# A change to a kernel

A Trainium2 kernel in Tile for eight cores. Each change is traced through the code before it is run; then its result is given, and at the end why.

## The inputs

From the reference program:

~~~python
kernel_name = 'mk_seq_postln_d1_jaxref_r8_f66fdf'
~~~

The reference program's inputs, by name, type and shape, before any split over the cores:

~~~text
L0_attn_x: bfloat16 [1, 2048, 128]
L0_attn_Wq: bfloat16 [128, 128]
L0_attn_bq: bfloat16 [128]
L0_attn_Wk: bfloat16 [128, 128]
L0_attn_bk: bfloat16 [128]
L0_attn_Wv: bfloat16 [128, 128]
L0_attn_bv: bfloat16 [128]
L0_attn_Wo: bfloat16 [128, 128]
L0_attn_bo: bfloat16 [128]
L0_ffn_router_w: bfloat16 [8, 128]
L0_ffn_expert_gate: bfloat16 [8, 128, 256]
L0_ffn_expert_up: bfloat16 [8, 128, 256]
L0_ffn_expert_down: bfloat16 [8, 256, 128]
L0_ffn_shared_gate: bfloat16 [128, 256]
L0_ffn_shared_up: bfloat16 [128, 256]
L0_ffn_shared_down: bfloat16 [256, 128]
~~~

## The kernel

This version passes the check below. Lines that stand in the diff are not repeated here, as marked.

~~~python
from concourse import mybir, bass
import contextlib
BF = mybir.dt.bfloat16
F32 = mybir.dt.float32
ACTF = mybir.ActivationFunctionType
OP = mybir.AluOpType
AX = mybir.AxisListType
PSUM = bass.MemoryType.PSUM
ET = mybir.EngineType
def input_shard_spec():
    return {}
def kernel(tc, ins, outs):
    nc = tc.nc
    x = ins["L0_attn_x"][0]
    out = outs[0][0]
# ... lines 16 to 28 stand in the diff
        ident = cst.tile([128, 128], BF, name="ident")
        nc.gpsimd.affine_select(out=ident[:], in_=ones[:], pattern=[[-1, 128]], compare_op=OP.is_equal,
                                fill=0.0, base=0, channel_multiplier=1)
        hm16 = cst.tile([128, 16], F32, name="hm16")
        nc.gpsimd.memset(hm16[:], 1.0)
        nc.gpsimd.affine_select(out=hm16[:], in_=hm16[:], pattern=[[-8, 16]], compare_op=OP.is_ge,
                                fill=0.0, base=0, channel_multiplier=1)
        nc.gpsimd.affine_select(out=hm16[:], in_=hm16[:], pattern=[[8, 16]], compare_op=OP.is_ge,
                                fill=0.0, base=7, channel_multiplier=-1)
        cm = cst.tile([128, 4, 128], BF, name="cm")
        nc.gpsimd.memset(cm[:], 0.0)
        nc.gpsimd.affine_select(out=cm[:], in_=cm[:], pattern=[[0, 4], [1, 128]], compare_op=OP.is_ge,
                                fill=-1.0e38, base=0, channel_multiplier=-1)
        xd = cst.tile([128, 9, 128], BF, name="xd")
        xs = cst.tile([128, 8, 128], BF, name="xs")
        wraw = cst.tile([128, 4, 128], BF, name="wraw")
        bcol = cst.tile([128, 4], BF, name="bcol")
        with tc.manual_schedule(engines={ET.SP, ET.Activation}):
            nc.scalar.dma_start(out=wraw[:, 0, :], in_=ins["L0_attn_Wq"][:, :])
            nc.scalar.dma_start(out=wraw[:, 1, :], in_=ins["L0_attn_Wk"][:, :])
            nc.scalar.dma_start(out=bcol[:, 0:1], in_=ins["L0_attn_bq"].rearrange("(p o) -> p o", o=1))
            nc.scalar.dma_start(out=bcol[:, 1:2], in_=ins["L0_attn_bk"].rearrange("(p o) -> p o", o=1))
# ... lines 51 to 62 stand in the diff
            nc.sync.dma_start(out=bor[:], in_=ins["L0_attn_bo"].rearrange("(o f) -> o f", o=1))
            nc.sync.dma_start(out=bcol[:, 2:3], in_=ins["L0_attn_bv"].rearrange("(p o) -> p o", o=1))
            nc.sync.dma_start(out=bcol[:, 3:4], in_=ins["L0_attn_bo"].rearrange("(p o) -> p o", o=1))
            GU = cst.tile([128, 9, 512], BF, name="GU")
            DN = cst.tile([128, 9, 2, 128], BF, name="DN")
            nc.sync.dma_start(out=GU[:, 0:8, 0:256], in_=ins["L0_ffn_expert_gate"].rearrange("e d f -> d e f"))
            nc.sync.dma_start(out=GU[:, 0:8, 256:512], in_=ins["L0_ffn_expert_up"].rearrange("e d f -> d e f"))
            nc.sync.dma_start(out=GU[:, 8, 0:256], in_=ins["L0_ffn_shared_gate"][:, :])
            nc.sync.dma_start(out=GU[:, 8, 256:512], in_=ins["L0_ffn_shared_up"][:, :])
            nc.sync.dma_start(out=DN[:, 0:8], in_=ins["L0_ffn_expert_down"].rearrange("e (p t) d -> p e t d", t=2))
            nc.sync.dma_start(out=DN[:, 8], in_=ins["L0_ffn_shared_down"].rearrange("(p t) d -> p t d", t=2))
        with tc.manual_schedule(engines={ET.PE, ET.Activation, ET.DVE, ET.Pool}):
            strip = cst.tile([128, 17], F32, name="strip")
            nc.vector.memset(strip[:, 0:8], 1.0)
# ... lines 77 to 89 stand in the diff
            nc.gpsimd.memset(mhalf[:], -0.5)
            iota8 = cst.tile([128, 8], F32, name="iota8")
            nc.gpsimd.iota(iota8[:], [[1, 8]], base=0, channel_multiplier=0, allow_small_or_imprecise_dtypes=True)
            nc.gpsimd.memset(vs[:, :, :, 8:9], 1.0)
            nc.gpsimd.tensor_copy(out=va[:, :, :, 8], in_=am[:].unsqueeze(2).broadcast_to([128, 9, 16]))
# ... lines 95 to 132 stand in the diff
                for i, s_ in enumerate(srcs):
                    nc.tensor.matmul(p[:, i].rearrange("p h d -> p (h d)"), s_, wT[:, 2, :], start=True, stop=True)
                for dst, m in outs_:
                    if m is None:
                        nc.vector.tensor_copy(out=dst, in_=p[:])
# ... lines 138 to 152 stand in the diff
                make_v([xdT[:, 0, :]], [(va[:, 0:1, :, 0:8], None)])
            def v_b():
                make_v([xdT[:, 8, :]], [(va[:, 8:9, :, 9:17], None)])
# ... lines 156 to 168 stand in the diff
            R1 = cst.tile([128, 136], BF, name="R1")
            R2 = cst.tile([128, 136], BF, name="R2")
            R4 = cst.tile([128, 8], BF, name="R4")
            R5 = cst.tile([1, 2, 136], BF, name="R5")
            def hilo(src, hi, lo, tmpname):
# ... lines 174 to 179 stand in the diff
                nc.vector.tensor_copy(out=wof[:], in_=pw[:])
                sm = cst.tile([128, 1], F32, name="wosum")
                nc.vector.tensor_reduce(out=sm[:], in_=wof[:], axis=AX.X, op=OP.add)
                nc.vector.tensor_scalar(out=sm[:], in0=sm[:], scalar1=1.0 / 128.0, scalar2=None, op0=OP.mult)
                nc.vector.tensor_scalar(out=wof[:], in0=wof[:], scalar1=sm[:, 0:1], scalar2=None, op0=OP.subtract)
                hilo(wof[:], R1[:, 0:128], R2[:, 0:128], "wo")
            rc = cst.tile([8, 128], F32, name="rc")
            rch = cst.tile([8, 2, 128], BF, name="rch")
            def prep_r1():
                sm = cst.tile([8, 1], F32, name="rsum")
                nc.vector.tensor_reduce(out=sm[:], in_=rw[:], axis=AX.X, op=OP.add)
                nc.vector.tensor_scalar(out=sm[:], in0=sm[:], scalar1=1.0 / 128.0, scalar2=None, op0=OP.mult)
                nc.vector.tensor_scalar(out=rc[:], in0=rw[:], scalar1=sm[:, 0:1], scalar2=None, op0=OP.subtract)
                hilo(rc[:], rch[:, 0, :], rch[:, 1, :], "r")
                sb = cst.tile([1, 1], F32, name="bsum")
                nc.vector.tensor_reduce(out=sb[:], in_=bor[:], axis=AX.X, op=OP.add)
                nc.vector.tensor_scalar(out=sb[:], in0=sb[:], scalar1=1.0 / 128.0, scalar2=None, op0=OP.mult)
                bf = cst.tile([1, 128], F32, name="bof")
                nc.vector.tensor_scalar(out=bf[:], in0=bor[:], scalar1=sb[:, 0:1], scalar2=None, op0=OP.subtract)
                hilo(bf[:], R5[:, 0, 0:128], R5[:, 1, 0:128], "b")
            def prep_r2():
                pr = ps_m.tile([128, 2, 8], BF, name="pr", tag="m")
                for i in range(2):
                    nc.tensor.transpose(out=pr[:, i, :], in_=rch[:, i, :], identity=ident[0:8, 0:8])
                nc.vector.tensor_copy(out=R3[:, 128:136], in_=pr[:, 0, :])
                nc.vector.tensor_copy(out=R4[:], in_=pr[:, 1, :])
            def prep_r3():
                pw = ps_m.tile([128, 16], F32, name="pwr", tag="m")
                nc.tensor.matmul(pw[:, 0:8], wraw[:, 3, :], R3[:, 128:136], start=True, stop=False)
                nc.tensor.matmul(pw[:, 0:8], wraw[:, 3, :], R4[:], start=False, stop=True)
                pb = ps_m.tile([1, 8], F32, name="pbr", tag="m")
                nc.tensor.matmul(pb[:], bcol[:, 3:4], R3[:, 128:136], start=True, stop=False)
                nc.tensor.matmul(pb[:], bcol[:, 3:4], R4[:], start=False, stop=True)
                wr = cst.tile([128, 8], F32, name="wr")
                nc.vector.tensor_copy(out=wr[:], in_=pw[:, 0:8])
                hilo(wr[:], R1[:, 128:136], R2[:, 128:136], "wr")
# ... lines 216 to 441 stand in the diff
            (recv,) = cc.sems
            cc.remote_dma_broadcast_einops(every[:].rearrange("p r a f -> p r (a f)"), ysend[:].rearrange("p a f -> p (a f)"),
                                           remote_sem=recv, repeat="R p f -> S p R f")
            cc.wait_inc(recv, 16, acquire=[every[:]])
        ov = out.rearrange("(n p) f -> p n f", p=128)
        nc.sync.dma_start(out=ov[:, 8:16, :], in_=every[:, :, 1, :])
        for r in range(8):
            eng = nc.scalar if r % 2 else nc.sync
            eng.dma_start(out=ov[:, 7 - r, :], in_=every[:, r, 0, :])
~~~

## The check

Each version is built for the chip and then run in the instruction-level simulator with its race detector on. The run must end, and the outputs must be finite and agree with the reference within bounds. A version can fail by a data race, a semaphore race, a deadlock, NaN or inf, wrong values, a read of memory that it has not written, or a refusal by the build. The simulator fills memory that was never written with NaN and refuses most reads of bytes that still belong to an earlier tile. Tile gives a tile its slot at its first write; tiles of one tag take their slots in the order in which the code first writes them, while other ready work may be reordered; a deadlock over slots is found when the kernel is built.

## Change 1, to the kernel above

~~~diff
--- before.py
+++ after.py
@@ -16,13 +16,14 @@
     SC = 1.0 / (8.0 ** 0.5)
     pid = nc.sync.partition_id()
     pidv = nc.vector.partition_id()
+    pidt = nc.tensor.partition_id()
     es = contextlib.ExitStack()
     with es:
         cst = es.enter_context(tc.tile_pool(name="cst", bufs=1))
         wk = es.enter_context(tc.tile_pool(name="wk", bufs=2))
         pp = es.enter_context(tc.tile_pool(name="pp", bufs=4))
         ps_s = es.enter_context(tc.tile_pool(name="ps_s", bufs=2, space=PSUM))
-        ps_m = es.enter_context(tc.tile_pool(name="ps_m", bufs=2, space=PSUM))
+        ps_m = es.enter_context(tc.tile_pool(name="ps_m", bufs=3, space=PSUM))
         ps_a = es.enter_context(tc.tile_pool(name="ps_a", bufs=1, space=PSUM))
         ones = cst.tile([128, 128], BF, name="ones")
         nc.gpsimd.memset(ones[:], 1.0)
@@ -51,12 +52,12 @@
             nc.scalar.dma_start(out=wraw[:, 2, :], in_=ins["L0_attn_Wv"][:, :])
             nc.sync.dma_start(out=xd[:, 0, :], in_=x[bass.ds((7 - pid) * 128, 128), :])
             nc.sync.dma_start(out=xd[:, 8, :], in_=x[bass.ds((8 + pid) * 128, 128), :])
+            nc.scalar.dma_start(out=wraw[:, 3, :], in_=ins["L0_attn_Wo"][:, :])
             nc.scalar.dma_start(out=xs[:], in_=x[0:1024, :].rearrange("(p j) f -> p j f", p=128))
             for s in range(1, 8):
                 off = ((s - 1) + ((s + pid) // 8) * (1 + pid)) * 128
                 off = nc.sync.snap(off, min_val=0, max_val=1920)
                 nc.sync.dma_start(out=xd[:, s, :], in_=x[bass.ds(off, 128), :])
-            nc.sync.dma_start(out=wraw[:, 3, :], in_=ins["L0_attn_Wo"][:, :])
             rw = cst.tile([8, 128], BF, name="rw")
             nc.sync.dma_start(out=rw[:], in_=ins["L0_ffn_router_w"][:, :])
             bor = cst.tile([1, 128], BF, name="bor")
@@ -77,13 +78,15 @@
             nc.vector.memset(strip[:, 8:17], 0.0)
             am = cst.tile([128, 9], F32, name="am")
             bm = cst.tile([128, 9], F32, name="bm")
-            hm = cst.tile([128, 4], F32, name="hm")
             va = cst.tile([128, 9, 16, 18], BF, name="va")
             vs = cst.tile([128, 8, 16, 9], BF, name="vs")
-            bcf = cst.tile([128, 2], F32, name="bcf")
+            bcf = cst.tile([128, 3], F32, name="bcf")
+            dum = cst.tile([128, 512], BF, name="dum")
+            nc.vector.memset(dum[:], 0.0)
             nc.vector.tensor_copy(out=am[:], in_=strip[:, bass.ds(pidv, 9)])
             nc.vector.tensor_scalar(out=bm[:], in0=am[:], scalar1=-1.0, scalar2=1.0, op0=OP.mult, op1=OP.add)
-            nc.vector.tensor_reduce(out=hm[:], in_=hm16[:].rearrange("p (g h) -> p h g", g=4), axis=AX.X, op=OP.add)
+            hmx = cst.tile([128, 16, 128], BF, name="hmx")
+            nc.vector.tensor_copy(out=hmx[:], in_=hm16[:].unsqueeze(2).broadcast_to([128, 16, 128]))
             warm = cst.tile([128, 1], F32, name="warm")
             nc.scalar.activation(out=warm[:], in_=hm16[:, 0:1], func=ACTF.Exp)
             mhalf = cst.tile([128, 1], F32, name="mhalf")
@@ -95,38 +98,41 @@
             nc.gpsimd.tensor_copy(out=va[:, :, :, 17], in_=bm[:].unsqueeze(2).broadcast_to([128, 9, 16]))
             R3 = cst.tile([128, 136], BF, name="R3")
             nc.gpsimd.tensor_scalar(out=R3[:, 0:128], in0=ident[:], scalar1=-1.0 / 128.0, scalar2=1.0, op0=OP.add, op1=OP.mult)
+            id4 = cst.tile([128, 128, 4], BF, name="id4")
+            nc.gpsimd.tensor_copy(out=id4[:], in_=ident[:].unsqueeze(2).broadcast_to([128, 128, 4]))
             wT = cst.tile([128, 3, 128], BF, name="wT")
             xdT = cst.tile([128, 9, 128], BF, name="xdT")
             xsT = cst.tile([128, 8, 128], BF, name="xsT")
             kts = cst.tile([128, 8, 128], BF, name="kts")
-            ktA = cst.tile([128, 9, 128], BF, name="ktA")
-            ktB = cst.tile([128, 9, 128], BF, name="ktB")
-            bdq = cst.tile([128, 2, 4, 128], BF, name="bdq")
+            ktd = cst.tile([128, 9, 128], BF, name="ktd")
+            bdq = cst.tile([128, 2, 16, 128], BF, name="bdq")
+            qb = cst.tile([128, 2, 128], BF, name="qb")
+            sels = {s_: nc.tensor.snap((s_ + pidt) // 8, min_val=0, max_val=1) for s_ in range(1, 8)}
+            def dummy(n, w=512):
+                for _ in range(n):
+                    pz = ps_m.tile([128, 512], F32, name="pz", tag="m")
+                    nc.tensor.matmul(pz[:, 0:w], dum[:, 0:128], dum[:, 0:w], start=True, stop=True)
             def transposes(dst, srcs):
                 n = len(srcs)
                 pt = ps_m.tile([128, n, 128], BF, name="pt", tag="m")
                 for i, s_ in enumerate(srcs):
                     nc.tensor.transpose(out=pt[:, i, :], in_=s_, identity=ident[:])
                 nc.vector.tensor_copy(out=dst, in_=pt[:])
-            def make_q(which, slot):
+            def q_proj(which, slot):
                 p = ps_m.tile([128, 128], F32, name="pq", tag="m")
                 nc.tensor.matmul(p[:], wT[:, 0, :], xdT[:, slot, :], start=True, stop=True)
-                nc.vector.scalar_tensor_tensor(out=bdq[:, which], in0=p[:].unsqueeze(1).broadcast_to([128, 4, 128]),
-                                               scalar=bcf[:, 0:1], in1=hm[:].unsqueeze(2).broadcast_to([128, 4, 128]),
-                                               op0=OP.add, op1=OP.mult)
+                nc.vector.tensor_scalar(out=qb[:, which, :], in0=p[:], scalar1=bcf[:, 0:1], scalar2=None, op0=OP.add)
+            def q_bd(which, lo, hi):
+                nc.vector.tensor_tensor(out=bdq[:, which, lo:hi, :], in0=qb[:, which, :].unsqueeze(1).broadcast_to([128, hi - lo, 128]),
+                                        in1=hmx[:, lo:hi, :], op=OP.mult)
             def make_k1(slot, dst):
                 p = ps_m.tile([128, 128], F32, name="pk1", tag="m")
                 nc.tensor.matmul(p[:], wT[:, 1, :], xdT[:, slot, :], start=True, stop=True)
                 nc.scalar.activation(out=dst, in_=p[:], func=ACTF.Identity, bias=bcf[:, 1:2])
-            def make_k(src, n, outs_):
+            def make_k(src, n, dst):
                 p = ps_m.tile([128, n, 128], F32, name="pk", tag="m")
                 nc.tensor.matmul(p[:].rearrange("p n t -> p (n t)"), wT[:, 1, :], src.rearrange("p n t -> p (n t)"), start=True, stop=True)
-                for dst, m in outs_:
-                    if m is None:
-                        nc.vector.tensor_scalar(out=dst, in0=p[:], scalar1=bcf[:, 1:2], scalar2=None, op0=OP.add)
-                    else:
-                        nc.vector.scalar_tensor_tensor(out=dst, in0=p[:], scalar=bcf[:, 1:2],
-                                                       in1=m.unsqueeze(2).broadcast_to([128, n, 128]), op0=OP.add, op1=OP.mult)
+                nc.vector.tensor_scalar(out=dst, in0=p[:], scalar1=bcf[:, 1:2], scalar2=None, op0=OP.add)
             def make_v(srcs, outs_):
                 n = len(srcs)
                 p = ps_m.tile([128, n, 16, 8], F32, name="pv", tag="m")
@@ -138,15 +144,22 @@
                     else:
                         nc.vector.tensor_tensor(out=dst, in0=p[:], in1=m.unsqueeze(2).unsqueeze(3).broadcast_to([128, n, 16, 8]), op=OP.mult)
             def head():
+                dummy(6)
                 transposes(wT[:, 0:2, :], [wraw[:, 0, :], wraw[:, 1, :]])
-                nc.vector.tensor_copy(out=bcf[:], in_=bcol[:, 0:2])
+                nc.vector.tensor_copy(out=bcf[:, 0:2], in_=bcol[:, 0:2])
                 transposes(xdT[:, 0:1, :], [xd[:, 0, :]])
-                make_q(0, 0)
-                make_k1(0, ktA[:, 0, :])
+                q_proj(0, 0)
+                make_k1(0, ktd[:, 0, :])
+                q_bd(0, 0, 4)
+                q_bd(0, 4, 8)
+                q_bd(0, 8, 16)
             def head_b():
                 transposes(xdT[:, 8:9, :], [xd[:, 8, :]])
-                make_q(1, 8)
-                make_k1(8, ktB[:, 8, :])
+                q_proj(1, 8)
+                make_k1(8, ktd[:, 8, :])
+                q_bd(1, 0, 8)
+            def bd2():
+                q_bd(1, 8, 16)
             def wv():
                 transposes(wT[:, 2:3, :], [wraw[:, 2, :]])
             def v_a():
@@ -156,13 +169,13 @@
             def st_t(lo, hi):
                 return lambda: transposes(xsT[:, lo:hi, :], [xs[:, s, :] for s in range(lo, hi)])
             def st_k(lo, hi):
-                return lambda: make_k(xsT[:, lo:hi, :], hi - lo, [(kts[:, lo:hi, :], None)])
+                return lambda: make_k(xsT[:, lo:hi, :], hi - lo, kts[:, lo:hi, :])
             def st_v(lo, hi):
                 return lambda: make_v([xsT[:, s, :] for s in range(lo, hi)], [(vs[:, lo:hi, :, 0:8], None)])
             def mx_t(lo, hi):
                 return lambda: transposes(xdT[:, lo:hi, :], [xd[:, s, :] for s in range(lo, hi)])
             def mx_k(lo, hi):
-                return lambda: make_k(xdT[:, lo:hi, :], hi - lo, [(ktA[:, lo:hi, :], am[:, lo:hi]), (ktB[:, lo:hi, :], bm[:, lo:hi])])
+                return lambda: make_k(xdT[:, lo:hi, :], hi - lo, ktd[:, lo:hi, :])
             def mx_v(lo, hi):
                 return lambda: make_v([xdT[:, s, :] for s in range(lo, hi)],
                                       [(va[:, lo:hi, :, 0:8], am[:, lo:hi]), (va[:, lo:hi, :, 9:17], bm[:, lo:hi])])
@@ -174,6 +187,7 @@
                 nc.vector.tensor_copy(out=hi, in_=src)
                 nc.vector.tensor_tensor(out=lo, in0=src, in1=hi, op=OP.subtract)
             def prep_wo():
+                nc.vector.tensor_copy(out=bcf[:, 2:3], in_=bcol[:, 2:3])
                 pw = ps_m.tile([128, 128], BF, name="pw", tag="m")
                 nc.tensor.transpose(out=pw[:], in_=wraw[:, 3, :], identity=ident[:])
                 wof = cst.tile([128, 128], F32, name="wof")
@@ -216,226 +230,265 @@
                 br = cst.tile([1, 8], F32, name="br")
                 nc.vector.tensor_copy(out=br[:], in_=pb[:])
                 hilo(br[:], R5[:, 0, 128:136], R5[:, 1, 128:136], "br")
-            accM = ps_a.tile([128, 16, 18], F32, name="accM")
-            accB = ps_a.tile([128, 16, 9], F32, name="accB")
+            acc = ps_a.tile([128, 16, 18], F32, name="acc")
             ysend = cst.tile([128, 2, 128], BF, name="ysend")
             units = []
-            def add_slot(qk, vaug, acc, first=False, last=False, diag=False):
+            def add_slot(qs, kt, vaug, cols, first=False, last=False, diag=False):
                 for u in range(2):
-                    units.append((qk, vaug, acc, first, last, diag, u))
-            add_slot([(0, ktA[:, 0, :])], va[:, 0, :, 0:9], accM[:, :, 0:9], first=True, diag=True)
-            add_slot([(1, ktB[:, 8, :])], va[:, 8, :, 9:18], accB, first=True, diag=True)
-            for s in (0, 1):
-                add_slot([(1, kts[:, s, :])], vs[:, s], accB)
+                    units.append((qs, kt, vaug, cols, first, last, diag, u))
+            add_slot(0, ktd[:, 0, :], va[:, 0, :, 0:9], slice(0, 9), first=True, diag=True)
+            add_slot(1, ktd[:, 8, :], va[:, 8, :, 9:18], slice(9, 18), diag=True)
             for s in range(1, 8):
-                add_slot([(0, ktA[:, s, :]), (1, ktB[:, s, :])], va[:, s], accM, last=(s == 7))
-            for s in range(2, 8):
-                add_slot([(1, kts[:, s, :])], vs[:, s], accB, last=(s == 7))
+                add_slot(bass.ds(sels[s], 1), ktd[:, s, :], va[:, s], slice(0, 18))
+            for s in range(8):
+                add_slot(1, kts[:, s, :], vs[:, s], slice(9, 18), last=(s == 7))
             NU = len(units)
             sps, pts = {}, {}
             def QK(i):
-                qk, vaug, acc, first, last, diag, u = units[i]
+                qs, kt, vaug, cols, first, last, diag, u = units[i]
                 sp = ps_s.tile([128, 2, 512], F32, name="sp", tag="s")
                 sps[i] = sp
                 if diag:
                     for gg in range(2):
                         nc.tensor.matmul(sp[:, gg, :], ident[:], cm[:].rearrange("p h q -> p (h q)"), start=True, stop=False,
                                          skip_group_check=True)
-                for k, (wq, kt) in enumerate(qk):
-                    for gg in range(2):
-                        g = 2 * u + gg
-                        r = slice(32 * g, 32 * g + 32)
-                        nc.tensor.matmul(sp[:, gg, :], kt[r, :], bdq[r, wq].rearrange("p h q -> p (h q)"),
-                                         start=(k == 0 and not diag), stop=(k == len(qk) - 1), skip_group_check=True)
+                for gg in range(2):
+                    h0 = 8 * u + 4 * gg
+                    if isinstance(qs, int):
+                        rhs = bdq[:, qs, h0:h0 + 4, :].rearrange("p h q -> p (h q)")
+                    else:
+                        rhs = bdq[:, qs, h0:h0 + 4, :].rearrange("p o h q -> p (o h q)")
+                    nc.tensor.matmul(sp[:, gg, :], kt, rhs, start=not diag, stop=True, skip_group_check=True)
             def EXP(i):
                 pt = pp.tile([128, 8, 128], BF, name="pt_", tag="p")
                 pts[i] = pt
                 nc.scalar.activation(out=pt[:].rearrange("p h q -> p (h q)"), in_=sps.pop(i)[:].rearrange("p g c -> p (g c)"),
                                      func=ACTF.Exp, scale=SC)
             def PV(i):
-                qk, vaug, acc, first, last, diag, u = units[i]
+                qs, kt, vaug, cols, first, last, diag, u = units[i]
                 pt = pts.pop(i)
                 for h in range(8):
                     H = 8 * u + h
-                    nc.tensor.matmul(acc[:, H, :], pt[:, h, :], vaug[:, H, :],
+                    nc.tensor.matmul(acc[:, H, cols], pt[:, h, :], vaug[:, H, :],
                                      start=(first and H == 0), stop=(last and H == 15), skip_group_check=True)
-            def tail(which, fin):
-                T = {}
+            class Tail:
+                pass
+            def mk_tail(which):
+                T = Tail()
                 slot_x = 0 if which == 0 else 8
-                def small(name, w=1):
-                    return wk.tile([128, w], F32, name=name)
-                def rstd(src_var, nm):
+                last = which == 1
+                def small(name, w=1, dt=F32):
+                    return wk.tile([128, w], dt, name=name)
+                def rstd(var, nm):
                     ve = small("ve" + nm)
-                    nc.gpsimd.tensor_scalar(out=ve[:], in0=src_var, scalar1=1e-5, scalar2=1.0, op0=OP.add, op1=OP.mult)
+                    nc.vector.tensor_scalar(out=ve[:], in0=var, scalar1=1e-5, scalar2=None, op0=OP.add)
                     rs = small("rs" + nm)
                     nc.gpsimd.tensor_tensor(out=rs[:], in0=ve[:], in1=mhalf[:], op=OP.pow)
                     return rs
-                def t0():
-                    num = T["num"] = fin()
+                def norm():
+                    num = acc[:, :, 9 * which:9 * which + 9]
                     rin = small("rin", 16)
                     nc.vector.reciprocal(out=rin[:], in_=num[:, :, 8])
-                    at = T["at"] = wk.tile([128, 16, 8], BF, name="at")
-                    nc.vector.tensor_tensor(out=at[:], in0=num[:, :, 0:8], in1=rin[:].unsqueeze(2).broadcast_to([128, 16, 8]), op=OP.mult)
-                def t1():
+                    T.at = wk.tile([128, 16, 8], BF, name="at")
+                    nc.vector.tensor_tensor(out=T.at[:], in0=num[:, :, 0:8], in1=rin[:].unsqueeze(2).broadcast_to([128, 16, 8]), op=OP.mult)
+                def att_t():
                     pT = ps_m.tile([128, 128], BF, name="pT", tag="m")
-                    nc.tensor.transpose(out=pT[:], in_=T["at"][:].rearrange("p h d -> p (h d)"), identity=ident[:])
-                    atT = T["atT"] = wk.tile([128, 128], BF, name="atT")
-                    nc.vector.tensor_scalar(out=atT[:], in0=pT[:], scalar1=bcol_f[:, 0:1], scalar2=None, op0=OP.add)
-                def t2():
-                    py = T["py"] = ps_m.tile([128, 136], F32, name="py", tag="m")
-                    nc.tensor.matmul(py[:], xdT[:, slot_x, :], R3[:], start=True, stop=False, skip_group_check=True)
-                    nc.tensor.matmul(py[:, 128:136], xdT[:, slot_x, :], R4[:], start=False, stop=False, skip_group_check=True)
+                    nc.tensor.transpose(out=pT[:], in_=T.at[:].rearrange("p h d -> p (h d)"), identity=ident[:])
+                    T.atT = wk.tile([128, 128], BF, name="atT")
+                    nc.vector.tensor_scalar(out=T.atT[:], in0=pT[:], scalar1=bcf[:, 2:3], scalar2=None, op0=OP.add)
+                def pre():
+                    T.py = ps_m.tile([128, 136], F32, name="py", tag="m")
+                    nc.tensor.matmul(T.py[:], xdT[:, slot_x, :], R3[:], start=True, stop=False, skip_group_check=True)
+                    nc.tensor.matmul(T.py[:, 128:136], xdT[:, slot_x, :], R4[:], start=False, stop=False, skip_group_check=True)
                     for i in range(2):
-                        nc.tensor.matmul(py[:], ones[0:1, :], R5[:, i, :], start=False, stop=False, skip_group_check=True)
-                    nc.tensor.matmul(py[:], T["atT"][:], R1[:], start=False, stop=False, skip_group_check=True)
-                    nc.tensor.matmul(py[:], T["atT"][:], R2[:], start=False, stop=True, skip_group_check=True)
-                    mx = T["mx"] = small("mx", 8)
-                    nc.vector.max(out=mx[:], in_=py[:, 128:136])
+                        nc.tensor.matmul(T.py[:], ones[0:1, :], R5[:, i, :], start=False, stop=False, skip_group_check=True)
+                def proj():
+                    nc.tensor.matmul(T.py[:], T.atT[:], R1[:], start=False, stop=False, skip_group_check=True)
+                    nc.tensor.matmul(T.py[:], T.atT[:], R2[:], start=False, stop=True, skip_group_check=True)
+                def yb():
+                    T.yb = wk.tile([128, 128], BF, name="yb")
+                    if last:
+                        nc.scalar.copy(out=T.yb[:], in_=T.py[:, 0:128])
+                    else:
+                        nc.vector.tensor_copy(out=T.yb[:], in_=T.py[:, 0:128])
+                def route():
+                    T.mx = small("mx", 8)
+                    nc.vector.max(out=T.mx[:], in_=T.py[:, 128:136])
                     ix = wk.tile([128, 8], mybir.dt.uint32, name="ix")
-                    nc.vector.max_index(out=ix[:], in_max=mx[:], in_values=py[:, 128:136])
-                    yb = T["yb"] = wk.tile([128, 128], BF, name="yb")
-                    nc.vector.tensor_copy(out=yb[:], in_=py[:, 0:128])
-                    ixf = small("ixf")
-                    nc.vector.tensor_copy(out=ixf[:], in_=ix[:, 0:1])
-                    oh = small("oh", 8)
-                    nc.vector.tensor_scalar(out=oh[:], in0=iota8[:], scalar1=ixf[:, 0:1], scalar2=None, op0=OP.is_equal)
-                    D1 = T["D1"] = wk.tile([128, 8, 128], BF, name="D1")
-                    for e in range(8):
-                        nc.vector.tensor_scalar(out=D1[:, e, :], in0=ident[:], scalar1=oh[:, e:e + 1], scalar2=None, op0=OP.mult)
+                    nc.vector.max_index(out=ix[:], in_max=T.mx[:], in_values=T.py[:, 128:136])
+                    oh = small("oh", 8, BF)
+                    nc.vector.tensor_tensor(out=oh[:], in0=iota8[:], in1=ix[:, 0:1].broadcast_to([128, 8]), op=OP.is_equal)
+                    T.D1 = wk.tile([128, 2, 128, 4], BF, name="D1")
+                    for hf in range(2):
+                        nc.vector.tensor_tensor(out=T.D1[:, hf], in0=id4[:], in1=oh[:, 4 * hf:4 * hf + 4].unsqueeze(1).broadcast_to([128, 128, 4]),
+                                                op=OP.mult)
+                def ln1():
                     st = small("st1", 6)
-                    nc.vector.bn_stats(out=st[:], in_=py[:, 0:128])
+                    nc.vector.bn_stats(out=st[:], in_=T.py[:, 0:128])
                     mv = small("mv1", 2)
                     nc.vector.bn_aggr(out=mv[:], in_=st[:])
-                    rs = T["rs"] = rstd(mv[:, 1:2], "1")
-                def t2b():
-                    rs = T["rs"]
-                    x1 = T["x1"] = wk.tile([128, 128], F32, name="x1")
-                    nc.vector.tensor_scalar(out=x1[:], in0=T["py"][:, 0:128], scalar1=rs[:, 0:1], scalar2=None, op0=OP.mult)
-                    c = T["c"] = small("c", 4)
-                    nc.vector.tensor_scalar(out=c[:, 0:1], in0=rs[:], scalar1=0.5, scalar2=None, op0=OP.mult)
-                    nc.vector.tensor_tensor(out=c[:, 1:2], in0=c[:, 0:1], in1=rs[:], op=OP.mult)
-                    th = small("th")
-                    nc.scalar.activation(out=th[:], in_=T["mx"][:, 0:1], func=ACTF.Tanh, scale=c[:, 0:1])
-                    sg = small("sg")
-                    nc.vector.tensor_scalar(out=sg[:], in0=th[:], scalar1=0.5, scalar2=0.5, op0=OP.mult, op1=OP.add)
-                    nc.vector.tensor_tensor(out=c[:, 2:3], in0=c[:, 0:1], in1=sg[:], op=OP.mult)
-                    nc.vector.scalar_tensor_tensor(out=c[:, 3:4], in0=c[:, 2:3], scalar=2.0, in1=c[:, 2:3], op0=OP.mult, op1=OP.mult)
-                def t3(hf):
+                    T.rs = rstd(mv[:, 1:2], "1")
+                def ln1b():
+                    c = T.c = small("c", 6)
+                    nc.vector.tensor_scalar(out=c[:, 0:1], in0=T.rs[:], scalar1=0.5, scalar2=None, op0=OP.mult)
+                    T.x1 = wk.tile([128, 128], F32, name="x1")
+                    if not last:
+                        nc.vector.tensor_tensor(out=c[:, 1:2], in0=c[:, 0:1], in1=T.rs[:], op=OP.mult)
+                    nc.vector.tensor_scalar(out=T.x1[:], in0=T.py[:, 0:128], scalar1=T.rs[:, 0:1], scalar2=None, op0=OP.mult)
+                def score():
+                    T.th = small("th")
+                    nc.scalar.activation(out=T.th[:], in_=T.mx[:, 0:1], func=ACTF.Tanh, scale=T.c[:, 0:1])
+                def score_b():
+                    c = T.c
+                    if last:
+                        nc.vector.scalar_tensor_tensor(out=c[:, 5:6], in0=T.th[:], scalar=1.0, in1=c[:, 0:1], op0=OP.add, op1=OP.mult)
+                    else:
+                        nc.vector.scalar_tensor_tensor(out=c[:, 5:6], in0=T.th[:], scalar=1.0, in1=c[:, 0:1], op0=OP.add, op1=OP.mult)
+                        nc.vector.tensor_scalar(out=c[:, 2:3], in0=c[:, 5:6], scalar1=0.5, scalar2=None, op0=OP.mult)
+                        nc.vector.tensor_tensor(out=c[:, 3:4], in0=c[:, 2:3], in1=c[:, 5:6], op=OP.mult)
+                def disp():
+                    T.xeT = wk.tile([128, 8, 128], BF, name="xeT")
+                    pe = ps_m.tile([128, 8, 128], BF, name="pe", tag="m")
+                    for hf in range(2):
+                        for e in range(4):
+                            nc.tensor.transpose(out=pe[:, 4 * hf + e, :], in_=T.yb[:], identity=T.D1[:, hf, :, e])
+                        eng = nc.scalar.copy if (last and hf == 0) else nc.vector.tensor_copy
+                        eng(out=T.xeT[:, 4 * hf:4 * hf + 4, :], in_=pe[:, 4 * hf:4 * hf + 4, :])
+                def y_t():
+                    pe = ps_m.tile([128, 128], BF, name="pes", tag="m")
+                    nc.tensor.transpose(out=pe[:], in_=T.yb[:], identity=ident[:])
+                    T.yT = wk.tile([128, 128], BF, name="yT")
+                    eng = nc.scalar.copy if last else nc.vector.tensor_copy
+                    eng(out=T.yT[:], in_=pe[:])
+                    T.hb = wk.tile([128, 2, 256], BF, name="hb")
+                T.pg = [None, None]
+                def gu_alloc():
+                    if last:
+                        t = ps_s.tile([128, 2, 512], F32, name="sp", tag="s")
+                        T.pg = [t[:, 0, :], t[:, 1, :]]
+                def gu_s():
+                    if not last:
+                        T.pg[0] = ps_m.tile([128, 512], F32, name="pg", tag="m")[:]
+                    nc.tensor.matmul(T.pg[0], T.yT[:], GU[:, 8, :], start=True, stop=True)
+                def gu_e(lo, hi):
+                    def f():
+                        if lo == 0 and not last:
+                            T.pg[1] = ps_m.tile([128, 512], F32, name="pg", tag="m")[:]
+                        for e in range(lo, hi):
+                            nc.tensor.matmul(T.pg[1], T.xeT[:, e, :], GU[:, e, :], start=(e == 0), stop=(e == 7))
+                    return f
+                def glu(k):
+                    def f():
+                        c, pg = T.c, T.pg[k]
+                        if last:
+                            sc = T.rs[:, 0:1] if k == 0 else c[:, 5:6]
+                            tg = wk.tile([128, 256], F32, name="tg")
+                            nc.scalar.activation(out=tg[:], in_=pg[:, 0:256], func=ACTF.Silu, scale=sc)
+                            nc.vector.scalar_tensor_tensor(out=T.hb[:, k, :], in0=tg[:], scalar=sc, in1=pg[:, 256:512], op0=OP.mult, op1=OP.mult)
+                        else:
+                            tg = wk.tile([128, 256], F32, name="tg")
+                            nc.scalar.activation(out=tg[:], in_=pg[:, 0:256], func=ACTF.Tanh, scale=c[:, 2 * k:2 * k + 1])
+                            a1 = wk.tile([128, 256], F32, name="a1")
+                            nc.vector.scalar_tensor_tensor(out=a1[:], in0=tg[:], scalar=1.0, in1=pg[:, 0:256], op0=OP.add, op1=OP.mult)
+                            nc.vector.scalar_tensor_tensor(out=T.hb[:, k, :], in0=a1[:], scalar=c[:, 2 * k + 1:2 * k + 2], in1=pg[:, 256:512],
+                                                           op0=OP.mult, op1=OP.mult)
+                    return f
+                def h_t(k):
+                    def f():
+                        if k == 0:
+                            T.hT = wk.tile([128, 2, 2, 128], BF, name="hT")
+                        ph = ps_m.tile([128, 2, 128], BF, name="ph", tag="m")
+                        hbv = T.hb[:].rearrange("p k (f t) -> p k t f", t=2)
+                        for t in range(2):
+                            nc.tensor.transpose(out=ph[:, t, :], in_=hbv[:, k, t, :], identity=ident[:])
+                        nc.vector.tensor_copy(out=T.hT[:, k], in_=ph[:])
+                    return f
+                def down(hf):
                     def f():
                         if hf == 0:
-                            T["xeT"] = wk.tile([128, 8, 128], BF, name="xeT")
-                        xeT, D1 = T["xeT"], T["D1"]
-                        pe = ps_m.tile([128, 512], F32, name="pe", tag="m")
-                        nc.tensor.matmul(pe[:], T["yb"][:], D1[:, 4 * hf:4 * hf + 4, :].rearrange("p e t -> p (e t)"), start=True, stop=True)
-                        nc.vector.tensor_copy(out=xeT[:, 4 * hf:4 * hf + 4, :].rearrange("p e t -> p (e t)"), in_=pe[:])
+                            T.eo = wk.tile([128, 8, 128], BF, name="eo")
+                            if last:
+                                T.pd = ps_s.tile([128, 2, 512], F32, name="sp", tag="s")
+                        if last:
+                            pd = T.pd[:, hf, :].rearrange("p (e d) -> p e d", e=4)
+                        else:
+                            pd = ps_m.tile([128, 4, 128], F32, name="pd", tag="m")[:]
+                        for t in range(2):
+                            nc.tensor.matmul(pd, T.hT[:, 1, t, :], DN[:, 4 * hf:4 * hf + 4, t, :], start=(t == 0), stop=(t == 1))
+                        eng = nc.scalar.copy if (last and hf == 0) else nc.vector.tensor_copy
+                        eng(out=T.eo[:, 4 * hf:4 * hf + 4, :], in_=pd)
                     return f
-                def t3s():
-                    pe = ps_m.tile([128, 128], BF, name="pes", tag="m")
-                    nc.tensor.transpose(out=pe[:], in_=T["yb"][:], identity=ident[:])
-                    T["yT"] = wk.tile([128, 128], BF, name="yT")
-                    nc.vector.tensor_copy(out=T["yT"][:], in_=pe[:])
-                def t4(k):
+                def pf_a():
+                    T.pf = ps_m.tile([128, 128], F32, name="pf", tag="m")
+                    for t in range(2):
+                        nc.tensor.matmul(T.pf[:], T.hT[:, 0, t, :], DN[:, 8, t, :], start=(t == 0), stop=False)
+                def pf_b(hf):
                     def f():
-                        if k == 0:
-                            T["hb"] = wk.tile([128, 2, 256], BF, name="hb")
-                        pg = ps_m.tile([128, 512], F32, name="pg", tag="m")
-                        if k == 0:
-                            nc.tensor.matmul(pg[:], T["yT"][:], GU[:, 8, :], start=True, stop=True)
-                        else:
-                            for e in range(8):
-                                nc.tensor.matmul(pg[:], T["xeT"][:, e, :], GU[:, e, :], start=(e == 0), stop=(e == 7))
-                        c = T["c"]
-                        tg = wk.tile([128, 256], F32, name="tg")
-                        nc.scalar.activation(out=tg[:], in_=pg[:, 0:256], func=ACTF.Tanh, scale=c[:, 2 * k:2 * k + 1])
-                        a1 = wk.tile([128, 256], F32, name="a1")
-                        nc.vector.scalar_tensor_tensor(out=a1[:], in0=tg[:], scalar=1.0, in1=pg[:, 0:256], op0=OP.add, op1=OP.mult)
-                        nc.vector.scalar_tensor_tensor(out=T["hb"][:, k, :], in0=a1[:], scalar=c[:, 2 * k + 1:2 * k + 2], in1=pg[:, 256:512],
-                                                       op0=OP.mult, op1=OP.mult)
+                        for e in range(4):
+                            nc.tensor.matmul(T.pf[:], T.D1[:, hf, :, e], T.eo[:, 4 * hf + e, :], start=False, stop=(hf == 1 and e == 3))
                     return f
-                def t5():
-                    ph = ps_m.tile([128, 2, 2, 128], BF, name="ph", tag="m")
-                    hbv = T["hb"][:].rearrange("p k (f t) -> p k t f", t=2)
-                    for k in range(2):
-                        for t in range(2):
-                            nc.tensor.transpose(out=ph[:, k, t, :], in_=hbv[:, k, t, :], identity=ident[:])
-                    T["hT"] = wk.tile([128, 2, 2, 128], BF, name="hT")
-                    nc.vector.tensor_copy(out=T["hT"][:], in_=ph[:])
-                    T["eo"] = wk.tile([128, 8, 128], BF, name="eo")
-                def t6(hf):
-                    def f():
-                        pd = ps_m.tile([128, 4, 128], F32, name="pd", tag="m")
-                        for t in range(2):
-                            nc.tensor.matmul(pd[:], T["hT"][:, 1, t, :], DN[:, 4 * hf:4 * hf + 4, t, :], start=(t == 0), stop=(t == 1))
-                        nc.vector.tensor_copy(out=T["eo"][:, 4 * hf:4 * hf + 4, :], in_=pd[:])
-                    return f
-                def t7():
-                    pf = T["pf"] = ps_m.tile([128, 128], F32, name="pf", tag="m")
-                    for t in range(2):
-                        nc.tensor.matmul(pf[:], T["hT"][:, 0, t, :], DN[:, 8, t, :], start=(t == 0), stop=False)
-                    for e in range(8):
-                        nc.tensor.matmul(pf[:], T["D1"][:, e, :], T["eo"][:, e, :], start=False, stop=(e == 7))
-                    z = wk.tile([128, 128], F32, name="z")
-                    nc.vector.tensor_tensor(out=z[:], in0=pf[:], in1=T["x1"][:], op=OP.add)
+                def ln2():
+                    z = T.z = wk.tile([128, 128], F32, name="z")
+                    nc.vector.tensor_tensor(out=z[:], in0=T.pf[:], in1=T.x1[:], op=OP.add)
                     st = small("st2", 6)
                     nc.vector.bn_stats(out=st[:], in_=z[:])
-                    mv = small("mv2", 2)
-                    nc.vector.bn_aggr(out=mv[:], in_=st[:])
-                    rs2 = rstd(mv[:, 1:2], "2")
-                    T["z"], T["mv2"], T["rs2"] = z, mv, rs2
-                def t8():
-                    nc.vector.tensor_scalar(out=ysend[:, which, :], in0=T["z"][:], scalar1=T["mv2"][:, 0:1], scalar2=T["rs2"][:, 0:1],
+                    T.mv2 = small("mv2", 2)
+                    nc.vector.bn_aggr(out=T.mv2[:], in_=st[:])
+                    T.rs2 = rstd(T.mv2[:, 1:2], "2")
+                def fin():
+                    nc.vector.tensor_scalar(out=ysend[:, which, :], in0=T.z[:], scalar1=T.mv2[:, 0:1], scalar2=T.rs2[:, 0:1],
                                             op0=OP.subtract, op1=OP.mult)
-                return [t0, t1, t2, t2b, t3(0), t3(1), t3s, t4(0), t4(1), t5, t6(0), t6(1), t7, t8]
-            bcol_f = cst.tile([128, 1], F32, name="bcol_f")
-            numA = cst.tile([128, 16, 9], F32, name="numA")
-            numB1 = cst.tile([128, 16, 9], F32, name="numB1")
-            numB = cst.tile([128, 16, 9], F32, name="numB")
-            def finA():
-                nc.vector.tensor_copy(out=bcol_f[:], in_=bcol[:, 2:3])
-                nc.vector.tensor_copy(out=numA[:], in_=accM[:, :, 0:9])
-                nc.vector.tensor_copy(out=numB1[:], in_=accM[:, :, 9:18])
-                return numA
-            def finB():
-                nc.vector.tensor_tensor(out=numB[:], in0=accB[:], in1=numB1[:], op=OP.add)
-                return numB
+                for k, v in list(locals().items()):
+                    if callable(v) and k != "T":
+                        setattr(T, "f_" + k, v)
+                return T
             fill = {i: [] for i in range(NU + 2)}
             fill[0] = [head_b, wv, v_a]
-            fill[1] = [st_t(0, 2), v_b]
-            fill[2] = [st_k(0, 2)]
-            fill[3] = [st_v(0, 2), mx_t(1, 4)]
-            fill[4] = [mx_k(1, 4)]
-            fill[5] = [mx_v(1, 4)]
-            fill[6] = [mx_t(4, 8)]
-            fill[7] = [mx_k(4, 8)]
-            fill[9] = [mx_v(4, 8)]
-            fill[11] = [st_t(2, 5)]
-            fill[12] = [st_k(2, 5)]
-            fill[13] = [st_v(2, 5)]
-            fill[14] = [st_t(5, 8)]
-            fill[15] = [st_k(5, 8)]
-            fill[16] = [st_v(5, 8)]
-            fill[17] = [prep_wo, prep_r1]
-            fill[18] = [prep_r2]
-            fill[20] = [prep_r3]
-            ta = tail(0, finA)
-            at_unit = 23
-            for k, stp in enumerate(ta[:-2]):
-                fill[min(at_unit + k, NU - 1)].append(stp)
-            late = ta[-2:]
+            fill[1] = [bd2, v_b, mx_t(1, 4)]
+            fill[2] = [mx_k(1, 4)]
+            fill[3] = [mx_v(1, 4)]
+            fill[5] = [mx_t(4, 8)]
+            fill[6] = [mx_k(4, 8)]
+            fill[7] = [mx_v(4, 8)]
+            fill[9] = [st_t(0, 4)]
+            fill[10] = [st_k(0, 4)]
+            fill[11] = [st_v(0, 4)]
+            fill[12] = [st_t(4, 8)]
+            fill[13] = [st_k(4, 8)]
+            fill[14] = [st_v(4, 8)]
+            fill[15] = [prep_wo, prep_r1]
+            fill[16] = [prep_r2]
+            fill[17] = [prep_r3]
+            TA, TB = mk_tail(0), mk_tail(1)
+            fill[18] = [TA.f_norm]
+            fill[19] = [TA.f_att_t, TA.f_pre]
+            fill[20] = [TA.f_proj, TA.f_yb, TA.f_route, TA.f_ln1]
+            fill[22] = [TA.f_ln1b, TA.f_y_t, TA.f_disp]
+            fill[24] = [TA.f_score, TA.f_score_b, TA.f_gu_s, TA.f_gu_e(0, 4)]
+            fill[25] = [TA.f_gu_e(4, 8)]
+            fill[26] = [TA.f_glu(0)]
+            fill[27] = [TA.f_glu(1)]
+            fill[28] = [TA.f_h_t(0)]
+            fill[29] = [TA.f_h_t(1)]
+            fill[30] = [TA.f_down(0)]
+            fill[31] = [TA.f_down(1), TA.f_pf_a]
+            fill[32] = [TA.f_pf_b(0), TA.f_pf_b(1), TA.f_ln2, TA.f_fin]
             head()
             QK(0)
             for i in range(NU):
                 EXP(i)
                 if i + 1 < NU:
                     QK(i + 1)
+                if i >= 1:
+                    PV(i - 1)
                 for f in fill[i]:
                     f()
-                if i >= 1:
-                    PV(i - 1)
+            TB.f_pre()
+            nc.scalar.activation(out=warm[:], in_=hm16[:, 0:1], func=ACTF.Silu)
             PV(NU - 1)
-            for f in late:
-                f()
-            for f in tail(1, finB):
+            for f in [TB.f_norm, TB.f_att_t, TB.f_proj, TB.f_yb, TB.f_route, TB.f_y_t, TB.f_ln1, TB.f_gu_alloc, TB.f_disp, TB.f_gu_s, TB.f_ln1b,
+                      TB.f_gu_e(0, 8), TB.f_score, TB.f_score_b, TB.f_glu(0), TB.f_glu(1), TB.f_h_t(0), TB.f_h_t(1), TB.f_down(0), TB.f_down(1),
+                      TB.f_pf_a, TB.f_pf_b(0), TB.f_pf_b(1), TB.f_ln2, TB.f_fin]:
                 f()
         every = cst.tile([128, 8, 2, 128], BF, name="every")
         with tc.collective(replica_groups=[list(range(8))], shared_outs=[every[:]], sems=1) as cc:
~~~

### Trace

1. Hunks in order.
   - `pidt = nc.tensor.partition_id()` is new and `ps_m` goes from 2 to 3 slots.
   - The `wraw[:, 3, :]` load moves to the scalar queue.
   - `hm` becomes `hmx` [128,16,128]; `bcf` gets a third column; `dum` is new.
   - `id4`, `ktd`, `qb` and `sels` are new; `bdq` becomes [128,2,16,128]; `dummy`, `q_proj` and `q_bd` are new.
   - `make_k` writes one destination without a mask; `head` and `head_b` are rearranged; `bd2` is new.
   - `prep_wo` writes `bcf[:, 2:3]`.
   - `accM` and `accB` become one `acc`; units, `QK` and `PV` are rewritten; `tail` becomes `mk_tail`; the fill table changes and PV moves ahead of the fills.

2. PSUM space. A `ps_s` tile is 2*512*4 = 4096 bytes, two banks, times 2 slots = 4. `ps_m` has 3 slots of one bank. `acc` is 16*18*4 = 1152 bytes, one bank. The sum is 8 of 8. The largest `m` tile is 2048 bytes: `pe` is 8*128*2, and `pk`, `pv`, `pg` with n=4 are 512 fp32. It fits. In SBUF the growth is about 12 KiB against small totals.

3. Is dynamic selection the same arithmetic as the old masks? `sels[s]` is (s+pid)//8. For pid 0 it is 0 for s=1..7; for pid 7 it is 1 for all; for pid 3, s=4 gives 0 and s=5 gives 1. `am[s]` is `strip[pid+s]`, 1 while pid+s<8, and the load's offset uses the same `(s + pid) // 8`. V stays masked by `am` and `bm`, the denominator columns 8 and 17 included, so the query that is not selected receives zeros. The bounds 0..1 hold, since 14//8 = 1. The rhs `bdq[:, qs, h0:h0 + 4, :]` has a leading dim of size 1 and 512 contiguous elements.

4. Block-diagonal queries. `hm16[p,h]` is 1 for 8h<=p<=8h+7, so `qb*hmx` keeps head h's rows. The contraction over 128 partitions then gives that head's score alone. QK's h0 = 8u+4gg and PV's H = 8u+h agree. The diagonal units open with `ident` times `cm` with start, then add with `start=not diag` False. Others start fresh in their own bank.

5. Are all reads preceded by writes? NU = 2*(2+7+8) = 34.
   - QK(0) reads `bdq[:,0,0:8]`, and QK(1) 8:16; `head` writes both.
   - QK(2), at i=1 before `fill[1]`, reads `bdq[:,1,0:8]` and `ktd[:,8]` from `head_b` in `fill[0]`. QK(3), at i=2, reads 8:16 from `bd2` in `fill[1]`.
   - QK(4), at i=3, reads slot 1 keys from `fill[2]`; QK(10), at i=9, slot 4 from `fill[6]`; QK(18), at i=17, `kts` from `fill[10]`.
   - PV(0) at i=1 follows `v_a`; PV(2) at i=3 follows `v_b`; PV(4) at i=5 follows `fill[3]`; PV(10) at i=11 follows `fill[7]`; PV(18) at i=19 follows `fill[11]`.
   - A dynamic slice may touch both halves of `bdq`; both are complete by QK(4).

6. Accumulation bits in `acc`. Only unit 0, H=0 has start. On the PSUM page of the Trainium skill a starting matmul clears the bits of the whole bank on its quadrants, and later ones overwrite where the bit is clear. Columns 9:18 are thus overwritten by unit 2 and added to later. No second start occurs.

7. Does tail A read an unfinished group? `TA.f_norm` in `fill[18]` follows PV(17), the last writer of columns 0:9. Units 18 to 33 touch only 9:18. The Trainium skill's PSUM page permits a synchronised read of a partial sum, and a bank shared by two engines is ordered by Tile's bank tracking. PV(18) then waits for DVE, and DVE waits on nothing later. The missing stop before the read is covered by `skip_group_check=True`, as far as the lines show.

8. Slots of tag `m` under program order. Tail A writes pT, py, then pes and pe after `ln1b` has last read py, then pg, pg, ph, ph, pd, pd, pf. pg0 is read in 26, pg1 in 27, and ph first writes in 28. pf is finished in 32. Tail B: py, pT, pes make three; pe takes pT's slot, whose reader is earlier. py ends in `ln1b`, pf comes much later. In tag `s`, `gu_alloc` and `T.pd` follow EXP(32) and EXP(33). No first write needs a later reader.

9. Dispatch by transpose. `nc.tensor.transpose(out=pe[...], in_=T.yb[:], identity=T.D1[:, hf, :, e])` passes an identity with zeroed rows and step 4. The tensor-engine page of the Trainium skill describes a transpose as `in.T @ identity`, so out[d,t] = yb[t,d]*oh[t,e], the wanted mask. Dtypes are all bf16. Each output run is 128 elements, even and aligned, so the word-pair rule holds. Whether a pass-through mode honours a zeroed diagonal is not said; this remains the least certain place.

10. Router and coefficients. `oh` compares fp32 `iota8` with uint32 `ix` broadcast; small integers are exact in fp32. `D1[p,hf,t,e]` = id4*oh, matching slices 4hf+e in `pf_b`. c5 = (th+1)*0.5rs = rs*sg; c2 = 0.5*rs*sg; c3 = c2*c5 = 0.5*rs²*sg², equal to the old 2*(0.5 rs sg)². For the last tail, silu(sc*G)*sc*U equals the tanh form. `c[:, 1:2]` is written only when tail A needs it.

11. Operand legality. `norm`, `ln2` and both `glu` forms each have one PSUM input. Pool handles only SBUF: `ve`, `mhalf`, `id4`. `bcf[:, 2:3]` is written in `fill[15]`, read in `fill[19]`. R5's router part comes in `fill[17]`, before `f_pre`. `dummy` reads `dum` after its memset, and pz is never read.

12. Python names. `locals()` in `mk_tail` holds the nested functions and free variables; `f_` attributes do not clash with `T.yb` or `T.c`. No printed line still reads `hm`, `ktA`, `accB` or `bcol_f`.

13. Forecast. No race, cycle or unwritten read was met. The riskiest new access is the transpose through masked `D1`, closed by `out = in.T @ identity`; next is the dynamic `bdq` operand, closed by `bd2` in `fill[1]`. A pass is the expectation, with refusal or wrong values from the transpose as the remainder.

Verdict before the run: it passes the check (chance of passing: 70 in 100).

### Result

The version passed the check.

## Why change 1 passed

A near version read memory that it had not written, or went out of bounds:

~~~text
concourse.bass_interp.WorkerFailure: Worker process crashed during simulation: 1 (exit code 1), 2 (exit code 1), 3 (exit code 1), 4 (exit code 1), 5 (exit code 1), 6 (exit code 1), 7 (exit code 1), 8 (exit code 1)
Worker 1 raised RuntimeError: Attempt to read data for sbuf tensor bdq_202 (id: 36) accessed memory that's uninitialized
(The other workers' errors are in this exception's `raised`, and on stderr.)
~~~

From that version to this one:

~~~diff
--- before.py
+++ after.py
@@ -153,6 +153,6 @@
                 q_bd(0, 0, 4)
                 q_bd(0, 4, 8)
+                q_bd(0, 8, 16)
             def head_b():
-                q_bd(0, 8, 16)
                 transposes(xdT[:, 8:9, :], [xd[:, 8, :]])
                 q_proj(1, 8)
~~~

The place most easily broken is the first read of the upper heads of `bdq`. The order is `head()`, `QK(0)`, then in trip i=0 `EXP(0)`, `QK(1)`, and only then `fill[0]`. Unit 1 has u=1, so `h0 = 8*u + 4*gg` gives 8 and 12, and `QK(1)` reads `bdq[:, 0, 8:16, :]`. In this version `q_bd(0, 8, 16)` stands in `head`, ahead of that read.

In the near version the same call stood in `head_b`, which runs from `fill[0]`. `QK(1)` was therefore traced before the write. Tile orders accesses as traced, so the later write could only become a write after the read. The message, `sbuf tensor bdq_202 ... uninitialized`, names the buffer. It does not name the reader, but moving that call is all that differs, and unit 1's matmuls in `QK(1)` are the only reads of `bdq[:, 0, 8:16, :]` traced before `head_b`. All eight workers crashed; the printed error is Worker 1's.

The rule comes from the code's order together with the message: a slice must be written in traced order before its first reader. The other halves keep it too: `head_b` in `fill[0]` precedes `QK(2)`, and `bd2` in `fill[1]` precedes `QK(3)`.

The trace in hindsight. Step 5 decided it: it places `q_bd(0, 8, 16)` in `head` before `QK(1)`, the very read that failed in the near version. Step 2's "growth is about 12 KiB" counts additions only: in constant tiles they are 12,804 bytes, the removals (with `ktd` set against `ktA` and `ktB`) 4,052, so the net is about 8.5 KiB before padding, still small. Step 6 names unit 2 alone, but unit 2 covers heads 0 to 7; unit 3 is the one that overwrites columns 9:18 of heads 8 to 15, by the same rule. The other steps hold as recounted. Step 8's "pe takes pT's slot" rests on slots coming from a free pool, since `py` is still live there. The result settles step 9's doubt about the transpose with a masked identity, and step 7's mid-bank read, for the simulator only; neither was run on a chip.

To carry over. When the fill of a buffer is split into parts spread over a software pipeline's stages, list each part's first reader, including the next-unit prefetch that is traced before the current trip's fill, and check that the part is written in code order before it.
